# A change to a kernel

A Trainium2 kernel in raw Bass. Each change is traced through the code before it is run; then its result is given, and at the end why.

## The inputs

The reference program's inputs, by name, type and shape:

~~~text
x: float32 [8, 1024, 512]
condB_zX: float32 [8]
condB_zY: float32 [8]
condB_zR: float32 [8]
itok_B_0_2: int32 [8]
itok_B_0_7: int32 [8]
itok_B_0_6: int32 [8]
L1_cond_W1: float32 [512, 128]
L1_cond_b1: float32 [128]
L1_cond_v: float32 [128]
L2_cond_weight: float32 [8, 512, 512]
L2_cond_bias: float32 [8, 512]
L3_cond_down_w: float32 [8, 512, 128]
L3_cond_down_b: float32 [8, 128]
L3_cond_up_w: float32 [8, 128, 512]
L3_cond_up_b: float32 [8, 512]
L3_cond_ln_g: float32 [8, 512]
L3_cond_ln_b: float32 [8, 512]
~~~

## The kernel

This version passes the check below. Parts that the changes do not touch are left out, as marked.

~~~python
from contextlib import ExitStack
import numpy as np
import concourse.bass as bass
from concourse import mybir
F32 = mybir.dt.float32
F32R = mybir.dt.float32r
I32 = mybir.dt.int32
ALU = mybir.AluOpType
ACT = mybir.ActivationFunctionType
AX = mybir.AxisListType
P = 128
BIG = -1.0e30
EPS = 1e-5
TABLE = 7
Z_X, Z_Y, CENTRE, MINUS_R, IS_PREFIX, IS_POSTFIX, IS_CLOZE = range(7)
def wait_past(eng, sem, count):
    if isinstance(count, int) and count <= 0:
        return
    eng.wait_ge(sem, count)
class Chain:
    def __init__(self, sem, per_batch):
        self.sem, self.per_batch, self.n = sem, per_batch, 0
# ... lines 23 to 30 left out
def build(nc, x, condB_zX, condB_zY, condB_zR, itok_B_0_2, itok_B_0_7, itok_B_0_6,
          L1_W1, L1_b1, L1_v, L2_w, L2_b, L3_dw, L3_db, L3_uw, L3_ub, L3_g, L3_b, out):
    B, S, D = x.shape
    A = L1_W1.shape[1]
    NJ = S // P
    KD = D // P
    NC = NJ // 2
    NSUB, NPROF = L2_w.shape[0], L3_dw.shape[0]
    assert A == P and NJ == 8 and KD == 4
    HALF = S // 2
    NB = NJ * NJ
    MASK = P + NB + NJ
    YB, XB, OB = 3, 4, 4
    with ExitStack() as ctx:
# ... lines 45 to 48 left out
        def sem(name):
            return ctx.enter_context(nc.semaphore(name))
# ... lines 51 to 57 left out
        raw3 = sb("raw3", [P, 3, B])
        iota_i = sb("iota_i", [P, NJ], I32)
        tok_i = sb("tok_i", [P, B], I32)
        tok_f = sb("tok_f", [P, B])
        table = sb("table", [P, TABLE, B])
        xn = sb("xn", [P, NC, 2, D + 2])
        xu = sb("xu", [P, NC, 2, D])
        xd = sb("xd", [P, 2, 2, D])
        cur = sb("cur", [P, TABLE])
        mask = sb("mask", [P, MASK])
        pn = sb("pn", [P, S])
        th_pt = sb("th_pt", [P, NJ, P + 1])
        th, pt = th_pt[:, :, :].rearrange("p j l -> p (j l)")[:, 0:S], th_pt
        alb = sb("alb", [P, S])
# ... lines 72 to 74 left out
        x2f = sb("x2f", [P, 2, S])
        x1, x1t, x2h, x2l = [], [], [], []
        for q in range(2):
            with nc.sbuf_tensor(f"x1t{q}", [P, KD, S], F32) as a:
                x1t.append(a)
            x2l.append(sb(f"x2l{q}", [P, KD, S], F32R))
            with nc.sbuf_tensor(f"x1{q}", [P, KD, NJ, P], F32) as a:
                x1.append(a)
            x2h.append(sb(f"x2h{q}", [P, KD, S], F32R))
        wn = sb("wn", [P, KD, D])
        wth = sb("wth", [P, KD, D], F32R)
        wtl = sb("wtl", [P, KD, D], F32R)
# ... lines 87 to 89 left out
        wu = sb("wu", [P, D])
        wuh = sb("wuh", [P, 2, D], F32R)
        wul = sb("wul", [P, 2, D], F32R)
# ... lines 93 to 95 left out
        rows = sb("rows", [P, D])
        bias = sb("bias", [P, 2, D], F32R)
        g_row = sb("g_row", [P, 2, D])
        zf = x2f[:, 0, :]
# ... lines 100 to 105 stand in the diff
        norm = sb("norm", [P, 2 * OB + 2])
        ve, rstd = norm[:, 0:OB], norm[:, OB:2 * OB]
# ... lines 108 to 118 stand in the diff
        GROUP_BANK = ((0, 1, 2), (3, 4, 2))
        GROUP_ORDER = (2, 0, 1)
        NG = len(GROUPS)
        off = [0]
# ... lines 123 to 127 left out
        KM = cols(NB)
        ARG = cols(2 * NJ + NB)
        EX = cols(2 * NJ + NB)
        E_ROW, KAP, ALH = EX[:, 0:NJ], EX[:, NJ:NJ + NB], EX[:, NJ + NB:]
# ... lines 132 to 137 stand in the diff
        wt_loaded = sem("wt_loaded")
        row_loaded = sem("row_loaded")
        up_loaded = sem("up_loaded")
        halo = sem("halo")
        c_done = sem("c_done")
        pool_a = sem("pool_a")
        scaled_rows = sem("scaled_rows")
        around = sem("around")
        own_done = sem("own_done")
        l0_done = sem("l0_done")
# ... lines 148 to 199 left out
        pool_own = sem("pool_own")
        x_loaded = [sem(f"x_loaded{c}") for c in range(NC)]
        below_added = [sem(f"below_added{c}") for c in range(NC)]
# ... lines 203 to 209 stand in the diff
            return t - ring if t >= ring else max(u for u in range(NJ) if u % ring == t % ring) - NJ
        def half(h):
            return slice(h * HALF, (h + 1) * HALF)
# ... lines 213 to 223 left out
        @block.sync
        def _(sp):
            def col(a):
# ... lines 227 to 239 stand in the diff
                def get(dst, lo, hi):
                    src = x[bass.ds(n, 1), lo:hi, :]
                    if hi - lo == size:
                        src = src.rearrange("b (j p) d -> p (b j) d", p=P)
                    else:
                        src = src.rearrange("b p d -> p (b d)")
                    sp.dma_start(dst, src).then_inc(x_loaded[c], 16)
                if c == 0:
                    get(xu[1:113, c, 0, :], 0, 112)
                    get(xu[113:P, c, 0, :], 112, P - 1)
                    get(xu[0:1, c, 0, :], 1, 2)
                    get(xu[:, c, 1, :], P - 1, 2 * P - 1)
                else:
                    get(xu[:, c, :, :], r0 - 1, r0 - 1 + size)
                get(xn[:, c, :, 1:D + 1], r0, r0 + size)
            def token(tok, n, count):
                return sp.value_load(tok.rearrange("(o b) -> o b", o=1)[:, bass.ds(n, 1)],
                                     min_val=0, max_val=count - 1)
            def load_rows(n):
                subject = token(itok_B_0_7, n, NSUB)
                profile = token(itok_B_0_6, n, NPROF)
                wait_past(sp, bias_ready, n)
                sp.wait_ge(table_made, 1)
                for i, (a, token_value) in enumerate(((L3_ub, profile), (L3_b, profile), (L2_b, subject))):
                    for p in (i, P // 2 + i):
                        sp.dma_start(rows[p:p + 1, :], a[bass.ds(token_value, 1), :]).then_inc(row_loaded, 16)
                wait_past(sp, wul_ready, n)
                sp.dma_start(wu[:, :], L3_uw[bass.ds(profile, 1), :, :].rearrange("s p h -> p (s h)")
                             ).then_inc(up_loaded, 16)
            def load_linear(n):
                subject = token(itok_B_0_7, n, NSUB)
                profile = token(itok_B_0_6, n, NPROF)
                wait_past(sp, wt_ps, 2 * n)
                wait_past(sp, bz_ps, n)
                sp.dma_start(wn[:, :, :], L2_w[bass.ds(subject, 1), :, :].rearrange(
                    "s (k p) h -> p (s k) h", p=P)).then_inc(wt_loaded, 16)
                sp.dma_start(wd[:, :, :], L3_dw[bass.ds(profile, 1), :, :].rearrange(
                    "s (k p) h -> p (s k) h", p=P)).then_inc(wt_loaded, 16)
                sp.dma_start(b_col[:, :], L2_b[bass.ds(subject, 1), :].rearrange(
                    "s (k p) -> p (s k)", p=P), allow_slow_non_contiguous=True).then_inc(wt_loaded, 16)
                wait_past(sp, bz_ready, n)
                sp.dma_start(bd_col[:, :], L3_db[bass.ds(profile, 1), :].rearrange("s p -> p s")
                             ).then_inc(wt_loaded, 16)
            def load_scale(n, q):
                profile = token(itok_B_0_6, n, NPROF)
                wait_past(sp, y_free, NJ * (n - 1) + CREDIT)
                sp.dma_start(g_row[:, q, :], L3_g[bass.ds(profile, 1), :].to_broadcast([P, D])
                             ).then_inc(g_loaded, 16)
            def load(n, q):
                load_rows(n)
                load_linear(n)
# ... lines 291 to 304 stand in the diff
                load(n + 1, 0)
            load_rows(B - 1)
            load_linear(B - 1)
            load_scale(B - 1, 1)
        @block.gpsimd
        def _(pool):
            own = [0]
            def link(ins):
# ... lines 313 to 322 stand in the diff
                    link(pool.affine_select(out=own_block, in_=own_block, compare_op=op, fill=BIG,
                                            base=0, pattern=[[-sign, P]], channel_multiplier=sign))
                for kind, (op, sign) in enumerate(((ALU.is_gt, 1), (ALU.is_gt, -1), (ALU.not_equal, 1))):
                    pairs = masks[:, kind, P:P + NB].rearrange("p (a b) -> p a b", b=NJ)
                    link(pool.affine_select(out=pairs, in_=pairs, compare_op=op, fill=BIG, base=0,
                                            pattern=[[sign, NJ], [-sign, NJ]], channel_multiplier=0))
                count = [masks[:, kind, P + NB:MASK] for kind in range(3)]
                link(pool.iota(iota_i[:, :], pattern=[[P, NJ]], base=1, channel_multiplier=1))
                link(pool.tensor_copy(count[0], iota_i[:, :]))
                link(pool.tensor_scalar(count[1], count[0], -1.0, float(S + 1), ALU.mult, ALU.add))
                pool.memset(count[2], float(S - 1)).then_inc(const_made, 1)
                link(pool.memset(ones[:, :], 1.0))
# ... lines 335 to 341 stand in the diff
                        src = src.rearrange("b (j p) d -> p (b j) d", p=P)
                    else:
                        src = src.rearrange("b p d -> p (b d)")
                    pool.dma_start(dst, src, accum_op=ALU.add).then_inc(below_added[c], 16)
                if c == NC - 1:
                    add(xu[:, c, 0, :], r0 + 1, r0 + 1 + P)
                    add(xu[0:112, c, 1, :], r0 + P + 1, r0 + P + 113)
                    add(xu[112:P - 1, c, 1, :], r0 + P + 113, S)
                    add(xu[P - 1:P, c, 1, :], S - 2, S - 1)
                else:
                    add(xu[:, c, :, :], r0 + 1, r0 + 1 + size)
# ... lines 353 to 358 stand in the diff
                pool.wait_ge(wul_ready, n + 1)
                pool.wait_ge(bias_h, n + 1)
                rest = bias[P // 2:P, q, :]
# ... lines 362 to 369 left out
            def finish(b, t):
                pool.wait_ge(scaled, NJ * b + t + 1)
                pool.wait_ge(base_stored[t % XB], 16 * (NJ // XB * b + t // XB) + 32)
                pool.dma_start(out[bass.ds(b, 1), blk(t), :].rearrange("b p d -> p (b d)"),
                               o_sb[:, t % OB, :], accum_op=ALU.add).then_inc(stored[t % OB], 16)
# ... lines 375 to 378 left out
            def rest_x2(n, q, k):
                pool.wait_ge(x2h_ready, KD * n + k + 1)
                pool.wait_ge(x2s, NG * (KD * n + k + 1))
                pool.tensor_tensor(x2l[q][:, k, :], x2f[:, k % 2, :], x2h[q][:, k, :].bitcast(F32),
                                   ALU.subtract).then_inc(x2l_ready, 1)
# ... lines 384 to 391 stand in the diff
                if m is not None:
                    add_below(m, 0)
                    add_below(m, 1)
                    add_below(m, 2)
                    add_below(m, 3)
# ... lines 397 to 399 left out
                if m is not None:
                    left_and_right(m, 0)
# ... lines 402 to 404 left out
                if m is not None:
                    left_and_right(m, 1)
# ... lines 407 to 425 left out
                if m is not None:
                    left_and_right(m, 2)
                if b is not None:
                    root(b, 6)
                if m is not None:
                    left_and_right(m, 3)
# ... lines 432 to 435 left out
                    finish(b, 7)
                if n is not None:
                    root(n, 0)
# ... lines 439 to 446 stand in the diff
            mm = pe.matmul
            def split_product(dst, parts, first, last):
                for q, (lhs, rhs) in enumerate(parts):
                    ins = mm(dst, lhs, rhs, start=first and q == 0, stop=last and q == len(parts) - 1,
                             skip_group_check=True)
                return ins
            def transpose_x1(n, q, c):
                pe.wait_ge(l0_done, NC * n + c + 1)
                wait_past(pe, *((wtl_ready, 2 * n - 1), (wtl_ready, 2 * n), (x1t_ready, NC * n + 1),
                                (x1t_ready, NC * n + 2))[c])
                pair = (pair_b, pair_a)[c % 2]
                for k in range(KD):
                    for j in range(2):
# ... lines 460 to 465 stand in the diff
                    wait_past(pe, x2s, KD * NG * n)
                for k in range(KD):
                    ins = mm(hidden_ps[h], w1[:, k, :], x1t[q][:, k, half(h)],
                             start=k == 0, stop=k == KD - 1)
                ins.then_inc(h_ps, 1)
            def spread_scores(n, h):
                pe.wait_ge(th_ready, 2 * n + h + 1)
                pe.wait_ge(x1t_ready, NC * n + 3)
                mm(pair_b[:, half(h)], v_col[:, 0:1].to_broadcast([P, P]), th[:, half(h)], start=True, stop=True
                   ).then_inc(sc_ps, 1)
            def scores_by_row(n):
                pe.wait_ge(th_ready, 2 * n + 2)
                for j in range(NJ):
                    ins = mm(SN[:, j:j + 1], th[:, blk(j)], v_col[:, :], start=True, stop=True)
                ins.then_inc(sn_ps, 1)
            def down_through_w(n):
                pe.wait_ge(wn_ready, n + 1)
                pe.wait_ge(th_ready, 2 * n + 2)
                for hb in range(KD):
                    for ob in range(KD):
                        ins = mm(pair_a[:, blk(hb)], wn[:, ob, blk(hb)], wd[:, ob, :],
                                 start=ob == 0, stop=ob == KD - 1)
                ins.then_inc(v_ps, 1)
                for ob in range(KD):
                    ins = mm(BZ, wd[:, ob, :], b_col[:, ob:ob + 1], start=ob == 0, stop=ob == KD - 1)
                ins.then_inc(bz_ps, 1)
            def block_sums(n):
                pe.wait_ge(ex_ready, n + 1)
                mm(ZG, ones[:, :], E_ROW, start=True, stop=True).then_inc(g_ps, 1)
            def transpose_w(n, q):
                pair = (pair_b, pair_a)[q]
                for hb in (2 * q, 2 * q + 1):
# ... lines 498 to 501 left out
                    for ob in range(KD):
                        o = (hb % 2) * D + ob * P
                        ins = pe.transpose(pair[:, o:o + P], wn[:, ob, blk(hb)], ident[:, :])
                ins.then_inc(wt_ps, 1)
            def transpose_p(n, h):
                pe.wait_ge(pn_ready, 2 * n + h + 1)
                pe.wait_ge(vl_ready, n + 1)
                pe.wait_ge(bz_ready, n + 1)
                for j in range(4 * h, 4 * h + 4):
                    ins = pe.transpose(pair_a[:, blk(j)], pn[:, blk(j)], ident[:, :])
                ins.then_inc(pt_ps, 1)
# ... lines 513 to 518 left out
            def pool_blocks(n, q, k, groups):
                for g in groups:
# ... lines 521 to 529 left out
                    for j in range(j0, j1):
                        o = (j - j0) * (P + 1)
                        ins = mm(front_ps[:, GROUP_BANK[k % 2][g], o:o + P + 1], x1[q][:, k, j, :],
# ... lines 533 to 547 left out
            def linear(b, q, t):
                y = ys[t % YB]
# ... lines 550 to 552 left out
                mm(y[:, :], rows_on[:, 0, :], bias[:, q, :], start=True, stop=False, skip_group_check=True)
# ... lines 554 to 560 left out
            def adapter_up(b, q, t):
                y = ys[t % YB]
# ... lines 563 to 566 left out
                    pe.wait_ge(zl_ready, 2 * b + t // (NJ // 2) + 1)
                mm(y[:, :], rows_on[:, 1, :], bias[:, q, :], start=False, stop=False, skip_group_check=True)
                ins = split_product(y[:, :], (
                    (zh[:, blk(t)], wuh[:, q, :]), (zh[:, blk(t)], wul[:, q, :]),
# ... lines 571 to 576 stand in the diff
                if b is not None:
                    adapter_up(b, 1 - q, 3)
                if n is not None:
                    pool_blocks(n, q, 0, (0,))
# ... lines 581 to 616 left out
                if m is not None:
                    transpose_x1(m, 1 - q, 2)
                    score_hidden(m, 1 - q, 0)
# ... lines 620 to 622 left out
                if m is not None:
                    score_hidden(m, 1 - q, 1)
                if n is not None:
                    adapter_up(n, q, 1)
                if m is not None:
                    spread_scores(m, 0)
                    spread_scores(m, 1)
                    scores_by_row(m)
                    down_through_w(m)
                    block_sums(m)
                if n is not None:
                    linear(n, q, 2)
                    linear(n, q, 3)
# ... lines 636 to 658 stand in the diff
            def keep_x1t(n, q, c):
                act.wait_ge(xt_ps, NC * n + c + 1)
                wait_past(act, y_ps, NJ * (n - 2) + 2 * c + 2)
                pair = (pair_b, pair_a)[c % 2]
                copy(x1t[q][:, :, c * 2 * P:(c + 1) * 2 * P],
                     pair[:, :].rearrange("p (k q) -> p k q", k=KD)).then_inc(x1t_ready, 1)
            def hidden(n, h):
                wait_past(act, p_mm, KD * n)
                act.wait_ge(h_ps, 2 * n + h + 1)
                act.activation(th[:, half(h)], hidden_ps[h], ACT.Tanh,
                               bias=b1_col[:, 0:1]).then_inc(th_ready, 1)
# ... lines 670 to 673 left out
            def row_exps(n):
                act.wait_ge(negm_ready, n + 1)
                for j in range(NJ):
                    ins = act.activation(pn[:, blk(j)], pn[:, blk(j)], ACT.Exp, bias=NEGM[:, j:j + 1],
# ... lines 678 to 693 left out
            def round_bias(n, q):
                act.wait_ge(row_loaded, 96 * n + 96)
                wait_past(act, y_free, NJ * (n - 1) + CREDIT)
                copy(bias[:, q, :], rows[:, :]).then_inc(bias_h, 1)
# ... lines 698 to 707 left out
            def round_x2(n, q, k):
                act.wait_ge(x2s, NG * (KD * n + k + 1))
                copy(x2h[q][:, k, :], x2f[:, k % 2, :]).then_inc(x2h_ready, 1)
            def adapter_relu(n, h):
# ... lines 712 to 714 left out
                act.activation(zf[:, half(h)], pair_a[:, half(h)], ACT.Relu,
                               bias=bz[:, 0:1]).then_inc(zf_ready, 1)
                act.activation(zh[:, half(h)], pair_a[:, half(h)], ACT.Relu,
                               bias=bz[:, 0:1]).then_inc(zf_ready, 1)
            def keep_x3(b, t):
                act.wait_ge(y_ps, NJ * b + t + 1)
                act.wait_ge(base_stored[t % XB], 16 * (NJ // XB * b + t // XB) + 16)
                copy(x3[:, t % XB, :], ys[t % YB][:, :]).then_inc(x3_ready, 1)
            def scale(b, t):
# ... lines 724 to 726 left out
                act.activation(o, o, ACT.Identity, scale=rstd[:, t % OB:t % OB + 1]).then_inc(scaled, 1)
            def store_base(b, t):
                act.wait_ge(x3_ready, NJ * b + t + 1)
                act.dma_start(out[bass.ds(b, 1), blk(t), :].rearrange("b p d -> p (b d)"),
# ... lines 731 to 742 stand in the diff
                    hidden(m, 1)
                    round_bias(m, 1 - q)
                    return
# ... lines 746 to 749 left out
                if b is not None:
# ... lines 751 to 754 left out
                    scale(b, 1)
                if m is not None:
                    reflect(m, 0)
                    reflect(m, 1)
                    reflect(m, 2)
                    reflect(m, 3)
# ... lines 761 to 764 left out
                if m is not None:
                    scale_rows(m, 0)
# ... lines 767 to 769 left out
                if m is not None:
                    centre(m, 0)
                if n is not None:
                    round_x2(n, q, 0)
                if b is not None:
                    scale(b, 2)
                if n is not None:
                    round_x2(n, q, 1)
                if m is not None:
                    scale_rows(m, 1)
                if b is not None:
                    scale(b, 3)
# ... lines 782 to 785 left out
                if b is not None:
                    scale(b, 4)
# ... lines 788 to 796 left out
                if m is not None:
                    centre(m, 1)
                    scale_rows(m, 2)
# ... lines 800 to 802 left out
                if m is not None:
                    keep_x1t(m, 1 - q, 0)
                if n is not None:
                    round_w(n, 1)
                if b is not None:
                    scale(b, 5)
                if m is not None:
                    scale_rows(m, 3)
                    centre(m, 2)
                    keep_x1t(m, 1 - q, 1)
                if b is not None:
                    scale(b, 6)
                    scale(b, 7)
# ... lines 816 to 818 left out
                if m is not None:
                    centre(m, 3)
# ... lines 821 to 823 left out
                if m is not None:
                    keep_x1t(m, 1 - q, 2)
                    hidden(m, 0)
                    keep_x1t(m, 1 - q, 3)
                    round_up(m, 1 - q)
                    hidden(m, 1)
                if n is not None:
# ... lines 831 to 837 stand in the diff
        @block.vector
        def _(dve):
            opening = Chain(dve_opening, 3)
# ... lines 841 to 844 left out
            def make_table():
                made = [0]
                def link(ins):
# ... lines 848 to 853 stand in the diff
                    link(dve.memset(rows_on_f[lo:lo + 3, 0, :], 1.0))
                    link(dve.memset(rows_on_f[lo:lo + 1, 0, :], 0.0))
# ... lines 856 to 862 stand in the diff
                link(dve.tensor_scalar(table[:, MINUS_R, :], zr, -1.0, None, ALU.mult))
                link(dve.tensor_scalar(table[:, IS_PREFIX, :], tok_f[:, :], 0.0, None, ALU.is_equal))
                link(dve.tensor_scalar(table[:, IS_POSTFIX, :], tok_f[:, :], 1.0, None, ALU.is_equal))
                centre, cloze = table[:, CENTRE, :], table[:, IS_CLOZE, :]
                link(dve.tensor_scalar(centre, zx, -2.0, 1.0, ALU.mult, ALU.add))
                link(dve.scalar_tensor_tensor(out=centre, in0=zy, scalar=-2.0, in1=centre,
                                              op0=ALU.mult, op1=ALU.add))
                link(dve.tensor_tensor(centre, centre, zr, ALU.add))
# ... lines 871 to 877 stand in the diff
                dve.tensor_copy(cur[:, :], table[:, :, bass.ds(n, 1)].rearrange("p a b -> p (a b)")
                                ).then_inc(cur_ready, 1)
                dve.wait_ge(cur_ready, n + 1)
            def take_mask(n):
                opening.mark(dve.tensor_scalar(mask[:, :], masks[:, 2, :], cur[:, IS_CLOZE:IS_CLOZE + 1],
                                             None, ALU.mult))
                for kind, col in ((1, IS_POSTFIX), (0, IS_PREFIX)):
                    opening.wait(dve, n)
                    opening.mark(dve.scalar_tensor_tensor(
                        out=mask[:, :], in0=masks[:, kind, :], scalar=cur[:, col:col + 1],
                        in1=mask[:, :], op0=ALU.mult, op1=ALU.add))
            def add_around(m, c):
                dve.wait_ge(scaled_rows, NC * m + c + 1)
                dve.wait_ge(pool_a, NC * m + c + 1)
# ... lines 892 to 897 stand in the diff
                                  ALU.mult).then_inc(own_done, 1)
            def diffuse(m, q, c):
                dve.wait_ge(own_done, NC * m + c + 1)
                wait_past(dve, y_ps, NJ * (m - 2) + 2 * c + 2)
                dve.tensor_tensor(x1[q][:, :, 2 * c:2 * c + 2, :].rearrange("p k j i -> p j k i"),
                                  xd[:, c % 2, :, :].rearrange("p j (k i) -> p j k i", i=P),
                                  xu[:, c, :, :].rearrange("p j (k i) -> p j k i", i=P),
                                  ALU.add).then_inc(l0_done, 1)
            def add_identity(n):
                dve.wait_ge(wt_loaded, 64 * n + 64)
                diagonal = wn[:, :, :].rearrange("p k h -> p (k h)")
                for k in range(KD):
                    d = diagonal[:, k * (D + P):k * (D + P) + P]
                    ins = dve.tensor_tensor(d, d, ident[:, :], ALU.add)
                ins.then_inc(wn_ready, 1)
            def mask_scores(n, h):
                if h == 0:
                    dve.wait_ge(dve_opening, opening.per_batch * n + opening.per_batch)
                wait_past(dve, pt_ps, 2 * n)
                spread = pair_b[:, half(h)].rearrange("p (j l) -> p j l", l=P)
                own_mask = mask[:, 0:P].rearrange("p (o l) -> p o l", o=1).to_broadcast([P, NJ // 2, P])
                dve.wait_ge(sc_ps, 2 * n + h + 1)
                if h == 0:
                    front.start()
                front.mark(dve.tensor_tensor(pn[:, half(h)].rearrange("p (j l) -> p j l", l=P),
                                             spread, own_mask, ALU.add))
                dve.tensor_reduce(MI[:, 4 * h:4 * h + 4], spread, AX.X, ALU.max).then_inc(sb_read, 1)
            def maxima(n):
# ... lines 926 to 930 left out
                front.mark(dve.tensor_tensor(by_j(KM), by_j(mask[:, P:P + NB]), mi_all, ALU.add))
# ... lines 932 to 941 left out
                dve.tensor_scalar(NEGM, M, -1.0, None, ALU.mult).then_inc(negm_ready, 1)
# ... lines 943 to 947 left out
            def block_weights(n):
                dve.wait_ge(g_ps, n + 1)
                dve.wait_ge(ex_ready, n + 1)
                front.mark(dve.tensor_tensor(prod[:, 0, :, :], ZG.rearrange("p (o i) -> p o i", o=1
                                             ).to_broadcast([P, NJ, NJ]), by_j(KAP), ALU.mult))
                front.wait(dve, n)
                dve.tensor_reduce(CC[:, 0:NJ], prod[:, 0, :, :], AX.X, ALU.add).then_inc(cc_ready, 1)
            def row_weights(n):
                dve.wait_ge(cc_ready, n + 1)
                front.mark(dve.tensor_tensor(ZT, ALH, CC[:, 0:NJ], ALU.mult))
                dve.wait_ge(p_exp, n + 1)
                front.wait(dve, n)
                front.mark(dve.tensor_tensor(ZT2, ZT, ZD, ALU.add))
                front.wait(dve, n)
                front.mark(dve.tensor_tensor(ZT, ZT2, mask[:, P + NB:MASK], ALU.mult))
# ... lines 963 to 966 left out
                dve.tensor_tensor(AL, ALH, RZ, ALU.mult).then_inc(al_ready, 1)
            def probabilities(n, h):
                for j in range(4 * h, 4 * h + 4):
                    ins = dve.scalar_tensor_tensor(out=pn[:, blk(j)], in0=pn[:, blk(j)],
                                                   scalar=RZ[:, j:j + 1], in1=ident[:, :],
                                                   op0=ALU.mult, op1=ALU.add)
                ins.then_inc(pn_ready, 1)
            def adapter_bias(n):
                dve.wait_ge(bz_ps, n + 1)
                wait_past(dve, zf_ready, 4 * n)
                dve.tensor_tensor(bz[:, :], BZ, bd_col[:, :], ALU.add).then_inc(bz_ready, 1)
# ... lines 978 to 982 left out
            def carry_products(n, k):
                dve.wait_ge(p_mm, KD * n + k + 1)
                for g, (j0, j1) in enumerate(GROUPS):
                    sums = front_ps[:, GROUP_BANK[k % 2][g], 0:(j1 - j0) * (P + 1)].rearrange(
                        "p (o i c) -> p o i c", o=1, c=P + 1)[:, :, :, P]
                    ins = dve.tensor_tensor(prod[:, k % 2, :, j0:j1], sums.to_broadcast([P, NJ, j1 - j0]),
                                            by_j(KAP)[:, :, j0:j1], ALU.mult)
# ... lines 990 to 992 left out
            def carry_sums(n, k):
                front.wait(dve, n)
                front.mark(dve.tensor_reduce(carry(k), prod[:, k % 2, :, :], AX.X, ALU.add))
            def add_carry(n, k, g):
# ... lines 997 to 1004 left out
                for j in range(j0, j1):
                    o = (j - j0) * (P + 1)
                    ins = dve.scalar_tensor_tensor(
                        out=x2f[:, k % 2, blk(j)], in0=alb[:, blk(j)], scalar=carry(k)[:, j:j + 1],
                        in1=front_ps[:, GROUP_BANK[k % 2][g], o:o + P], op0=ALU.mult, op1=ALU.add)
# ... lines 1010 to 1014 left out
            def moments(b, t):
# ... lines 1016 to 1019 left out
                back.mark(dve.bn_stats(stats[:, r, :], ys[t % YB][:, :]))
# ... lines 1021 to 1025 left out
                dve.tensor_scalar(ve[:, r:r + 1], mv[:, r, 1:2], EPS, None, ALU.add).then_inc(ve_ready, 1)
            def subtract_mean(b, q, t):
                dve.wait_ge(g_loaded, 16 * b + 16)
                dve.scalar_tensor_tensor(out=o_sb[:, t % OB, :], in0=ys[t % YB][:, :],
# ... lines 1030 to 1035 stand in the diff
                    moments(b, 1)
                if n is not None:
                    block_weights(n)
                if b is not None:
# ... lines 1040 to 1046 left out
                if m is not None:
                    take_scalars(m)
# ... lines 1049 to 1118 left out
                if m is not None:
                    times_x(m, 3)
                    diffuse(m, 1 - q, 3)
                    take_mask(m)
# ... lines 1123 to 1125 left out
                if m is not None:
                    add_identity(m)
                    mask_scores(m, 0)
                    mask_scores(m, 1)
            dve.sem_inc(y_free, CREDIT)
            for slot in range(XB):
# ... lines 1132 to 1134 left out
_INS = ["x", "condB_zX", "condB_zY", "condB_zR", "itok_B_0_2", "itok_B_0_7", "itok_B_0_6",
# ... lines 1136 to 1150 left out
~~~

## The check

Each version is built for the chip and then run in the instruction-level simulator with its race detector on. The run must end, and the outputs must be finite and agree with the reference within bounds. A version can fail by a data race, a semaphore race, a deadlock, NaN or inf, wrong values, a read of memory that it has not written, or a refusal by the build. The simulator fills memory that was never written with NaN and refuses most reads of bytes that still belong to an earlier tile. The race detector takes semaphore waits and drains, with what follows from them, as order. Queue order serves between TensorE's matmuls and transposes, except in the row-tile case below; on another engine it does not order a compute instruction's write after an earlier compute instruction's read, whatever the distance. It also counts as data races, when nothing orders them, two engines on one PSUM bank and 32-partition quadrant, reads included; two matmuls from different row tiles of one tiling mode into one bank and quadrant; and two Pool instructions in which different Q7 cores both read or both write the same 16 partitions, the cores being counted from each operand's start partition. A wait on an engine's compute instruction covers its earlier compute instructions. Most reads of SBUF or PSUM bytes last written under another tensor's name are refused, padding included.

## Change 1, to the kernel above

~~~diff
--- before.py
+++ after.py
@@ -100,6 +100,10 @@
         zh = sb("zh", [P, S], F32R)
         zl = sb("zl", [P, S], F32R)
         x3 = sb("x3", [P, XB, D])
+        strip = x3[:, 0, 0:3 * P - 2]
+        beside = x3[:, 1, 0:P]
+        edges = x3[:, XB - 1, :]
+        own0 = x2f[:, :, :].rearrange("p i (j d) -> p i j d", j=2)
         o_sb = sb("o_sb", [P, OB, D])
         stats = sb("stats", [P, OB, 6])
         mv = sb("mv", [P, OB, 2])
@@ -108,11 +112,13 @@
         minus_half, carrier = norm[:, 2 * OB:2 * OB + 1], norm[:, 2 * OB + 1:2 * OB + 2]
         ys = [ps(f"y{i}", D) for i in range(YB)]
         NF = 5
+        W_UP, W_HERE, W_DOWN = 0, P - 1, 2 * P - 2
         front_ps = ctx.enter_context(nc.psum_tensor("front_ps", [P, NF, 512], F32))
         pair_a = front_ps[:, 0:2, :].rearrange("p b n -> p (b n)")
         pair_b = front_ps[:, 2:4, :].rearrange("p b n -> p (b n)")
         cbank = front_ps[:, 4, :]
         hidden_ps = (cbank, pair_a[:, 0:512])
+        row_ps = [ys[0][:, :], ys[1][:, :], ys[2][:, :], cbank, ys[0][:, :], ys[1][:, :], ys[2][:, :], ys[0][:, :]]
         SN, ZG = cbank[:, 0:NJ], cbank[:, NJ:2 * NJ]
         BZ = pair_a[:, 512:513]
         GROUPS = ((0, 3), (3, 6), (6, 8))
@@ -132,6 +138,13 @@
         ZD, CC, ZT, RZ, AL = cols(NJ), cols((KD + 1) * NJ), cols(NJ), cols(NJ), cols(NJ)
         ZT2 = cols(NJ)
         const_in = sem("const_in")
+        scalars_in = sem("scalars_in")
+        edges_clear = sem("edges_clear")
+        edges_in = sem("edges_in")
+        strip_made = sem("strip_made")
+        beside_made = sem("beside_made")
+        rows_summed = sem("rows_summed")
+        rows_taken = sem("rows_taken")
         const_made = sem("const_made")
         table_made = sem("table_made")
         cur_ready = sem("cur_ready")
@@ -203,7 +216,7 @@
         base_stored = [sem(f"base_stored{i}") for i in range(XB)]
         stored = [sem(f"stored{i}") for i in range(OB)]
         CREDIT = NJ
-        CONST_DMAS, CONST_MADE = 7, 3
+        CONST_DMAS, SCALAR_DMAS, CONST_MADE = 3, 4, 3
         X_DMAS = [5] + [2] * (NC - 1)
         BELOW_DMAS = [1] * (NC - 1) + [4]
         def before(t, ring):
@@ -227,13 +240,23 @@
                 return a.rearrange("(p o) -> p o", o=1)
             def spread(a):
                 return a.rearrange("(o b) -> o b", o=1).to_broadcast([P, B])
+            def load_scalars():
+                for q, z in enumerate((condB_zX, condB_zY, condB_zR)):
+                    sp.dma_start(raw3[:, q, :], spread(z)).then_inc(scalars_in, 16)
+                sp.dma_start(tok_i[:, :], spread(itok_B_0_2)).then_inc(scalars_in, 16)
+            def load_first(c):
+                r0 = c * 2 * P
+                sp.dma_start(xn[:, c, :, 1:D + 1], x[0:1, r0:r0 + 2 * P, :].rearrange(
+                    "b (j p) d -> p (b j) d", p=P)).then_inc(x_loaded[c], 16)
+            def load_edges():
+                sp.wait_ge(edges_clear, 1)
+                sp.dma_start(edges[P - 1:P, :], x[0:1, 1:2, :].rearrange("b p d -> p (b d)")).then_inc(edges_in, 16)
+                sp.dma_start(edges[0:1, :], x[0:1, S - 2:S - 1, :].rearrange("b p d -> p (b d)")
+                             ).then_inc(edges_in, 16)
             def load_constants():
                 sp.dma_start(w1[:, :, :], L1_W1.rearrange("(k p) a -> p k a", p=P)).then_inc(const_in, 16)
                 sp.dma_start(b1_col[:, :], col(L1_b1)).then_inc(const_in, 16)
                 sp.dma_start(v_col[:, :], col(L1_v)).then_inc(const_in, 16)
-                for q, z in enumerate((condB_zX, condB_zY, condB_zR)):
-                    sp.dma_start(raw3[:, q, :], spread(z)).then_inc(const_in, 16)
-                sp.dma_start(tok_i[:, :], spread(itok_B_0_2)).then_inc(const_in, 16)
             def load_x(n, c):
                 r0, size = c * 2 * P, 2 * P
                 wait_past(sp, l0_done, NC * (n - 1) + c + 1)
@@ -291,14 +314,18 @@
                 load_scale(n, q)
                 for c in range(NC):
                     load_x(n + 1, c)
-            load_x(0, 0)
+            load_first(0)
+            load_scalars()
+            load_first(1)
+            load_edges()
+            load_first(2)
+            load_first(3)
             load_constants()
-            for c in range(1, NC):
-                load_x(0, c)
             load_linear(0)
             load_rows(0)
             load_scale(0, 0)
             for c in range(NC):
+                sp.wait_ge(rows_summed, min(2 * c + 3, NJ))
                 load_x(1, c)
             with sp.Fori(1, B - 2, 2) as n:
                 load(n, 1)
@@ -313,10 +340,14 @@
                 own[0] += 1
                 ins.then_inc(pool_own, 1)
                 pool.wait_ge(pool_own, own[0])
-            def constants():
+            def diagonals():
+                link(pool.memset(strip, 0.0))
+                pool.affine_select(out=strip, in_=strip, compare_op=ALU.not_equal, fill=1.0, base=P - 1,
+                                   pattern=[[-1, 3 * P - 2]], channel_multiplier=1).then_inc(strip_made, 1)
                 link(pool.memset(ident[:, :], 0.0))
                 pool.affine_select(out=ident[:, :], in_=ident[:, :], compare_op=ALU.not_equal, fill=1.0,
                                    base=0, pattern=[[-1, P]], channel_multiplier=1).then_inc(const_made, 1)
+            def constants():
                 link(pool.memset(masks[:, :, :], 0.0))
                 for kind, (op, sign) in enumerate(((ALU.is_ge, 1), (ALU.is_ge, -1), (ALU.not_equal, 1))):
                     own_block = masks[:, kind, 0:P]
@@ -335,7 +366,7 @@
                 pool.memset(minus_half[:, :], -0.5).then_inc(const_made, 1)
             def add_below(m, c):
                 r0, size = c * 2 * P, 2 * P
-                pool.wait_ge(x_loaded[c], 16 * X_DMAS[c] * m + 16 * X_DMAS[c])
+                pool.wait_ge(x_loaded[c], 16 * X_DMAS[c] * m + 16)
                 def add(dst, lo, hi):
                     src = x[bass.ds(m, 1), lo:hi, :]
                     if hi - lo == size:
@@ -353,6 +384,11 @@
             def left_and_right(m, c):
                 pool.wait_ge(halo, NC * m + c + 1)
                 wait_past(pool, l0_done, NC * m + c - 1)
+                pool.tensor_tensor(xd[:, c % 2, :, :], xn[:, c, :, 0:D], xn[:, c, :, 2:D + 2],
+                                   ALU.add).then_inc(pool_a, 1)
+            def first_left_and_right(c):
+                pool.wait_ge(halo, c + 1)
+                wait_past(pool, scaled_rows, c - 1)
                 pool.tensor_tensor(xd[:, c % 2, :, :], xn[:, c, :, 0:D], xn[:, c, :, 2:D + 2],
                                    ALU.add).then_inc(pool_a, 1)
             def bias_rest(n, q):
@@ -384,8 +420,9 @@
             def program(b, n, m, q):
                 if n is None and b is None:
                     for c in range(NC):
-                        add_below(m, c)
-                        left_and_right(m, c)
+                        first_left_and_right(c)
+                    constants()
+                    open_slots()
                     return
                 if b is not None:
                     root(b, 1)
@@ -439,8 +476,7 @@
             def open_slots():
                 for slot in range(OB):
                     pool.dma_start(o_sb[0:1, slot, :], L3_g[0:1, :]).then_inc(stored[slot], 16)
-            open_slots()
-            constants()
+            diagonals()
             run(pool, program)
         @block.tensor
         def _(pe):
@@ -460,6 +496,24 @@
                         ins = pe.transpose(pair[:, k * 2 * P + j * P:k * 2 * P + (j + 1) * P],
                                            x1[q][:, k, 2 * c + j, :], ident[:, :])
                 ins.then_inc(xt_ps, 1)
+            def sum_rows(t):
+                c = t // 2
+                pe.wait_ge(x_loaded[c], 16)
+                if t % 2 == 1 and c < NC - 1:
+                    pe.wait_ge(x_loaded[c + 1], 16)
+                if t == 0 or t == NJ - 1:
+                    pe.wait_ge(edges_in, 32)
+                if t == 4 or t == 5 or t == 6:
+                    pe.wait_ge(rows_taken, t - 3)
+                if t == 7:
+                    pe.wait_ge(rows_taken, 5)
+                def tile_of(u):
+                    return xn[:, u // 2, u % 2, 1:D + 1] if 0 <= u < NJ else edges
+                mm(row_ps[t], beside, tile_of(t), start=True, stop=False, skip_group_check=True)
+                mm(row_ps[t], strip[:, W_DOWN:W_DOWN + P], tile_of(t - 1), start=False, stop=False,
+                   skip_group_check=True)
+                mm(row_ps[t], strip[:, W_UP:W_UP + P], tile_of(t + 1), start=False, stop=True,
+                   skip_group_check=True).then_inc(rows_summed, 1)
             def score_hidden(n, q, h):
                 pe.wait_ge(x1t_ready, NC * n + 2 * h + 2)
                 if h == 0:
@@ -571,6 +625,32 @@
                     (zl[:, blk(t)], wuh[:, q, :])), False, True)
                 ins.then_inc(u_ps, 1)
             def program(b, n, m, q):
+                if n is None and b is None:
+                    pe.wait_ge(strip_made, 1)
+                    pe.wait_ge(beside_made, 1)
+                    for t in range(4):
+                        sum_rows(t)
+                    pe.wait_ge(const_made, 1)
+                    transpose_x1(m, 1 - q, 0)
+                    sum_rows(4)
+                    sum_rows(5)
+                    transpose_x1(m, 1 - q, 1)
+                    sum_rows(6)
+                    sum_rows(7)
+                    transpose_x1(m, 1 - q, 2)
+                    pe.wait_ge(const_in, 16 * CONST_DMAS)
+                    pe.wait_ge(rows_taken, 4)
+                    score_hidden(m, 1 - q, 0)
+                    transpose_x1(m, 1 - q, 3)
+                    score_hidden(m, 1 - q, 1)
+                    spread_scores(m, 0)
+                    spread_scores(m, 1)
+                    scores_by_row(m)
+                    down_through_w(m)
+                    pe.wait_ge(const_made, CONST_MADE)
+                    block_sums(m)
+                    transpose_p(m, 0)
+                    return
                 if n is not None:
                     transpose_alpha(n)
                     transpose_p(n, 1)
@@ -636,23 +716,31 @@
                     adapter_up(n, q, 2)
                 if m is not None:
                     transpose_p(m, 0)
-            pe.wait_ge(const_made, CONST_MADE)
-            pe.wait_ge(table_made, 1)
             run(pe, program)
         @block.scalar
         def _(act):
             def copy(dst, src):
                 return act.activation(dst, src, ACT.Identity)
             def reflect(m, c):
-                act.wait_ge(x_loaded[c], 16 * X_DMAS[c] * m + 16 * X_DMAS[c])
+                act.wait_ge(x_loaded[c], 16 * X_DMAS[c] * m + 16)
                 copy(xn[:, c, :, 0:D + 2:D + 1], xn[:, c, :, 2:D:D - 3]).then_inc(halo, 1)
             def scale_rows(m, c):
                 act.wait_ge(cur_ready, m + 1)
-                act.wait_ge(below_added[c], 16 * BELOW_DMAS[c] * m + 16 * BELOW_DMAS[c])
+                act.wait_ge(below_added[c], 16 * BELOW_DMAS[c] * m)
                 act.activation(xu[:, c, :, :], xu[:, c, :, :], ACT.Identity,
                                scale=cur[:, Z_Y:Z_Y + 1]).then_inc(scaled_rows, 1)
+            def scale_sides(c):
+                act.wait_ge(cur_ready, 1)
+                act.wait_ge(pool_a, c + 1)
+                act.activation(xu[:, c, :, :], xd[:, c % 2, :, :], ACT.Identity,
+                               scale=cur[:, Z_X:Z_X + 1]).then_inc(scaled_rows, 1)
+            def first_centre(c):
+                wait_past(act, l0_done, c - 1)
+                act.activation(own0[:, c % 2, :, :], xn[:, c, :, 1:D + 1], ACT.Identity,
+                               bias=cur[:, CENTRE:CENTRE + 1], scale=cur[:, MINUS_R:MINUS_R + 1]
+                               ).then_inc(c_done, 1)
             def centre(m, c):
-                act.wait_ge(around, NC * m + c + 1)
+                act.wait_ge(around, NC * (m - 1) + c + 1)
                 act.activation(xd[:, c % 2, :, :], xn[:, c, :, 1:D + 1], ACT.Identity,
                                bias=cur[:, CENTRE:CENTRE + 1], scale=cur[:, MINUS_R:MINUS_R + 1]
                                ).then_inc(c_done, 1)
@@ -731,12 +819,21 @@
                               x3[:, t % XB, :]).then_inc(base_stored[t % XB], 16)
             def program(b, n, m, q):
                 if n is None and b is None:
-                    for c in range(NC):
-                        reflect(m, c)
-                        scale_rows(m, c)
-                        if c > 0:
-                            keep_x1t(m, 1 - q, c - 1)
-                        centre(m, c)
+                    reflect(m, 0)
+                    reflect(m, 1)
+                    scale_sides(0)
+                    first_centre(0)
+                    reflect(m, 2)
+                    scale_sides(1)
+                    first_centre(1)
+                    reflect(m, 3)
+                    scale_sides(2)
+                    keep_x1t(m, 1 - q, 0)
+                    first_centre(2)
+                    scale_sides(3)
+                    keep_x1t(m, 1 - q, 1)
+                    first_centre(3)
+                    keep_x1t(m, 1 - q, 2)
                     hidden(m, 0)
                     keep_x1t(m, 1 - q, 3)
                     round_up(m, 1 - q)
@@ -831,7 +928,6 @@
                     scale(n, 0)
                 if m is not None:
                     round_bias(m, 1 - q)
-            act.wait_ge(const_in, 16 * CONST_DMAS)
             run(act, program)
             for q in range(OB):
                 act.wait_ge(stored[q], 16 * (B * NJ // OB) + 16)
@@ -848,6 +944,7 @@
                     made[0] += 1
                     ins.then_inc(dve_setup, 1)
                     dve.wait_ge(dve_setup, made[0])
+                dve.memset(edges, 0.0).then_inc(edges_clear, 1)
                 link(dve.memset(rows[:, :], 0.0))
                 link(dve.memset(rows_on_f[:, :, :], 0.0))
                 for lo in (0, P // 2):
@@ -856,7 +953,10 @@
                     link(dve.memset(rows_on_f[lo:lo + 2, 1, :], -1.0))
                     link(dve.memset(rows_on_f[lo:lo + 1, 1, :], 1.0))
                 link(dve.tensor_copy(rows_on[:, :, :], rows_on_f[:, :, :]))
-                dve.wait_ge(const_in, 16 * CONST_DMAS)
+                dve.wait_ge(strip_made, 1)
+                dve.tensor_tensor(beside, strip[:, W_HERE - 1:W_HERE - 1 + P], strip[:, W_HERE + 1:W_HERE + 1 + P],
+                                  ALU.add).then_inc(beside_made, 1)
+                dve.wait_ge(scalars_in, 16 * SCALAR_DMAS)
                 zx, zy, zr = (raw3[:, q, :] for q in range(3))
                 link(dve.tensor_copy(tok_f[:, :], tok_i[:, :]))
                 link(dve.tensor_copy(table[:, Z_X:Z_Y + 1, :], raw3[:, 0:2, :]))
@@ -871,7 +971,6 @@
                 link(dve.tensor_scalar(cloze, table[:, IS_PREFIX, :], -1.0, 1.0, ALU.mult, ALU.add))
                 dve.tensor_tensor(cloze, cloze, table[:, IS_POSTFIX, :], ALU.subtract).then_inc(table_made, 1)
                 dve.wait_ge(table_made, 1)
-                dve.wait_ge(const_made, CONST_MADE)
             def take_scalars(n):
                 opening.start()
                 wait_past(dve, c_done, NC * n)
@@ -892,6 +991,25 @@
                 dve.scalar_tensor_tensor(out=xu[:, c, :, :], in0=xd[:, c % 2, :, :], scalar=cur[:, Z_X:Z_X + 1],
                                          in1=xu[:, c, :, :], op0=ALU.mult, op1=ALU.add
                                          ).then_inc(around, 1)
+            def add_rows(c):
+                dve.wait_ge(scaled_rows, c + 1)
+                for j in range(2):
+                    dve.wait_ge(rows_summed, 2 * c + j + 1)
+                    ins = dve.scalar_tensor_tensor(out=xu[:, c, j, :], in0=row_ps[2 * c + j],
+                                                   scalar=cur[:, Z_Y:Z_Y + 1], in1=xu[:, c, j, :],
+                                                   op0=ALU.mult, op1=ALU.add)
+                    ins.then_inc(rows_taken, 1)
+                dve.wait_ge(rows_taken, 2 * c + 2)
+            def first_times_x(c):
+                dve.wait_ge(c_done, c + 1)
+                dve.tensor_tensor(own0[:, c % 2, :, :], own0[:, c % 2, :, :], xn[:, c, :, 1:D + 1],
+                                  ALU.mult).then_inc(own_done, 1)
+            def first_diffuse(q, c):
+                dve.wait_ge(own_done, c + 1)
+                dve.tensor_tensor(x1[q][:, :, 2 * c:2 * c + 2, :].rearrange("p k j i -> p j k i"),
+                                  own0[:, c % 2, :, :].rearrange("p j (k i) -> p j k i", i=P),
+                                  xu[:, c, :, :].rearrange("p j (k i) -> p j k i", i=P),
+                                  ALU.add).then_inc(l0_done, 1)
             def times_x(m, c):
                 dve.wait_ge(c_done, NC * m + c + 1)
                 dve.tensor_tensor(xd[:, c % 2, :, :], xd[:, c % 2, :, :], xn[:, c, :, 1:D + 1],
@@ -1030,6 +1148,18 @@
                                          scalar=mv[:, t % OB, 0:1], in1=g_row[:, q, :],
                                          op0=ALU.subtract, op1=ALU.mult).then_inc(y_free, 1)
             def program(b, n, m, q):
+                if n is None and b is None:
+                    take_scalars(m)
+                    for c in range(NC):
+                        first_times_x(c)
+                        add_rows(c)
+                        first_diffuse(1 - q, c)
+                    dve.wait_ge(const_made, CONST_MADE)
+                    take_mask(m)
+                    add_identity(m)
+                    mask_scores(m, 0)
+                    mask_scores(m, 1)
+                    return
                 if n is not None:
                     maxima(n)
                 if b is not None:
~~~

### Trace

1. Hunks in order.
   - Views `strip`, `beside`, `edges` are cut from `x3` slots 0, 1 and 3, and `own0` from `x2f`. `row_ps` names `ys[0..2]` and `cbank`.
   - Seven semaphores are added, and `CONST_DMAS` is split 3 + 4.
   - SP gets `load_first`, `load_scalars`, `load_edges`, and a `rows_summed` wait before `load_x(1, c)`.
   - Pool splits `constants`, gets `first_left_and_right`, and moves `open_slots`.
   - PE gets `sum_rows` and a prologue, and loses its `table_made` wait.
   - ACT gets `scale_sides`, `first_centre` and new counts for `x_loaded`, `below_added` and `around`.
   - DVE gets `edges` clearing, `beside`, `add_rows`, `first_times_x`, `first_diffuse` and a prologue.

2. Do the diagonals give the right rows? `affine_select` puts 1 where 127 + p - f = 0, so f = p + 127. `beside` adds columns 126+i and 128+i, so its ones are at i = p+1 and i = p-1. `W_DOWN` = 254 gives p = 127+i, which is only row 127 of tile t-1 into row 0. `W_UP` = 0 gives row 0 of tile t+1 into row 127. The last slice ends at 382 = 3P-2, the view's width. For t=0, `edges` row 127 holds x[1]; for t=7, row 0 holds x[S-2]. Both match the old reflected rows.

3. Who writes those bytes first? DVE clears `edges` and increments `edges_clear`; SP waits for it before both row DMAs; PE waits for `edges_in` 32, the full count of two DMAs. `strip` is cleared, linked and filled, then `strip_made` gates DVE and PE, and `beside_made` gates PE. All are read under the name `x3`. The zeros keep NaN out of the unused rows.

4. Are the tiles present at each `sum_rows`? t=1 reads tile 2 and waits for `x_loaded[1]`; t=3 waits for `x_loaded[2]`; t=5 for `x_loaded[3]`; t=6 and t=7 stay in chunk 3 or behind it. PE reads columns 1 to D, while `reflect` writes only 0 and D+1.

5. PSUM reuse: t=4 writes `ys[0]` after `rows_taken` 1, t=5 `ys[1]` after 2, t=6 `ys[2]` after 3, t=7 `ys[0]` after 5, each being the previous tenant's read. `cbank` holds t=3; `score_hidden(0)` comes after `rows_taken` 4. Could `linear(0, ...)` overwrite row 7 early? `transpose_x1(..., 3)` waited for `l0_done` 4, and DVE had waited for `rows_taken` 8 before that increment. Closed. Each product is 512 fp32 columns, one bank; the three matmuls start with `start=True` and then accumulate in TensorE order, as the Trainium skill's PSUM page describes.

6. Is `add_rows` legal and ordered? Its `in0` is PSUM and `in1` SBUF, so only one tensor input is in PSUM, within the limit that page sets. `scaled_rows` c+1 orders ACT's `xu` write. The final wait for `rows_taken` 2c+2 orders both halves before `first_diffuse`, and also orders the reads of `cur` in `add_rows` before the next `take_scalars`. That matters, since the VectorE page says its DRAIN does not make a same-engine read after a write safe.

7. `xd` in batch 0: Pool writes slot 0 for c=2 after `scaled_rows` 1, and slot 1 for c=3 after 2, so the `scale_sides` reads are over. In batch 1, c=0 waits for `l0_done` 3, and DVE had waited for `scaled_rows` 3 before it; c=1 waits for 4 likewise.

8. `own0`: `first_centre(2)` waits for `l0_done` 1 and `first_centre(3)` for 2. `first_times_x` follows `c_done`, and `first_diffuse` follows `own_done`. The later DVE write of `x2f` comes behind `p_mm`-gated work of PE, itself behind `l0_done` 4; the first lines of `add_carry` are left out, but `carry_products` on that queue shows this wait.

9. Do the rebased counts agree? Batch 0 gives `x_loaded[0]` 16, batch 1 adds 80, and the wait for m=1 is 80+16 = 96. For c=1: 32+16 = 48. `below_added` gets nothing in batch 0; m=1 waits for 16 (c<3) or 64 (c=3). `around` gets nothing in batch 0; m=1, c=0 waits for 1. For general m each grows by one batch. `halo`, `pool_a`, `scaled_rows`, `c_done`, `own_done` and `l0_done` still rise by 4.

10. Can `load_x(1, c)` overwrite `xn` while a neighbour sum still reads it? The last reader of chunk c is t = 2c+2, so 2c+3 sums: 3, 5, 7, and 8 for c=3. `l0_done` covers ACT, Pool and DVE readers through `c_done` and `scaled_rows`. These waits also keep batch 1's `x_loaded` increments behind the waits for 16.

11. Deadlock walk. PE does sums 0 to 3 with no `rows_taken` wait. ACT reaches `scale_sides(2)` once Pool has `halo` 3 and `scaled_rows` 1. `keep_x1t(0)` needs `l0_done` 1, which needs `c_done` 1 and `rows_summed` 2. `first_centre(2)` follows, giving `c_done` 3. Sum 7 needs `rows_taken` 5: `scaled_rows` 3, `c_done` 3 and `rows_summed` 5 are all available. Transpose 2 needs `rows_summed` 6. `first_centre(3)` stands before `keep_x1t(2)`, so `c_done` 4 does not depend on it. SP's `load_rows(0)` needs `table_made`, which needs only scalars and `strip_made`. No cycle appears.

12. Removed waits. ACT's `const_in` wait served `b1_col`; `hidden` waits for `h_ps`, behind PE's `const_in` 48. PE's `table_made` wait served `rows_on`; `beside_made` comes later on DVE than the linked copy into `rows_on`. `ident` is covered by `const_made` 1 on PE, `ones` by 3 before `block_sums`, `masks` by DVE's wait for 3 before `take_mask`. `open_slots` moves later only on Pool, still ahead of any `finish`.

13. `x3` reuse: `keep_x3` waits for `y_ps`, behind all PE reads of `strip`, `beside` and `edges`; DVE's read of `strip` comes before `beside_made`, which PE waited for. The arithmetic zX(left+right) + zY(up+down) + x(centre - R x) is unchanged.

14. No fault found. The riskiest new access is the batch 1 refill of `xn`, still read by the neighbour's matmul; `sp.wait_ge(rows_summed, min(2 * c + 3, NJ))` closes it. Some general PE program lines are left out, so a prologue call missing against them cannot be excluded, but the printed lines are consistent. The forecast is a pass.

Verdict before the run: it passes the check (chance of passing: 85 in 100).

### Result

The version passed the check.

## Why change 1 passed

A near version failed with a data race:

~~~text
RaceCondition: Single-core race (core 0)
WRITE(xn) without proper synchronization with prior op READ(xn) which is PE instruction #8, but this WRITE is only synchronized with PE instructions through #6. The current op is SDMA packets on HWDGE queue of SP (qSPDynamicHW) engines 0,1,2,3,4,5,6,7,8,9,10,11,12,13,14,15 (#29 on engine 0).
Prior Instruction I-1330 :  PE Matmult out=[dt.float32@y2_set:[[512, 128], [1, 512]]] in=[dt.float32@xn_set+515:[[4112, 128], [1, 512]], dt.float32@x3_set+254:[[2048, 128], [1, 128]]] start_tensor_calc=False stop_tensor_calc=False tile_size=(128, 128) tile_position=(0, 0) 
[cut]
~~~

From that version to this one:

~~~diff
--- before.py
+++ after.py
@@ -326,4 +326,5 @@
             load_scale(0, 0)
             for c in range(NC):
+                sp.wait_ge(rows_summed, min(2 * c + 3, NJ))
                 load_x(1, c)
             with sp.Fori(1, B - 2, 2) as n:
~~~

The riskiest place is the refill of `xn` for batch 1. In batch 0 the matmuls of `sum_rows(t)` read tiles t-1, t and t+1 straight from `xn`, so for c < 3 chunk c is last read by t = 2c+2, one sum beyond the chunk's own two; chunk 3 is last read by t = 7.

The existing guard in `load_x` waits for `l0_done` c+1. DVE raises it after `add_rows(c)`, which has waited only for `rows_summed` 2c+2. For c=0 that orders PE through the third matmul of t=1, instruction #6.

The near version's message shows this gap. PE #8 writes `y2` with `strip` at offset 254, which is `W_DOWN`, and reads `xn_set+515`: chunk 0, tile 1, column 1, since a tile is D+2 = 514 wide. That is the second matmul of `sum_rows(2)`. The SP DMA that overwrites those bytes was synchronized only through #6.

The one differing line, `sp.wait_ge(rows_summed, min(2 * c + 3, NJ))`, waits for 3 sums at c=0, covering #9 and so #8. For later chunks it gives 5, 7 and 8, the last capped because t=7 is the last sum. The deciding rule is the check's, shown by the message: a DMA's overwrite of bytes that a matmul reads needs a wait that covers the earlier read. No chip run was made of either version.

The trace in hindsight. The forecast was right. Step 10 decided it: it named t = 2c+2 as the last reader of chunk c and recounted the waits as 3, 5, 7 and 8. The near version's message bears out the count for c=0, the only chunk it reports. Step 8 rested partly on the left-out first lines of `add_carry`, and step 14 on left-out PE program lines. The pass settles both doubts for the simulator only.

To carry over. When matmuls begin to read neighbouring tiles directly from a buffer that a DMA refills, find the last sum that reads each chunk and check that the refill's wait counts that sum, not only the chunk's own completion.
